# A change to a kernel

A Trainium2 kernel in raw Bass. Each change is traced through the code before it is run; then its result is given, and at the end why.

## The inputs

The reference program's inputs, by name, type and shape:

~~~text
x: float32 [32, 256, 512]
adj: float32 [256, 256]
L0_gnn_wq: float32 [256]
L0_gnn_wk: float32 [256]
L0_gnn_bm: float32 [256]
L1_gnn_W_lang: float32 [512, 512]
L1_gnn_W_grav: float32 [512, 512]
L1_gnn_W_V: float32 [512, 512]
L1_gnn_W_O: float32 [512, 512]
L1_gnn_gate_logit: float32 []
L1_gnn_log_sigma: float32 []
L2_gnn_bias: float32 [512]
L3_gnn_W_lang: float32 [512, 512]
L3_gnn_W_grav: float32 [512, 512]
L3_gnn_W_V: float32 [512, 512]
L3_gnn_W_O: float32 [512, 512]
L3_gnn_gate_logit: float32 []
L3_gnn_log_sigma: float32 []
~~~

## The kernel

This version passes the check below. Parts that the changes do not touch are left out, as marked.

~~~python
from contextlib import ExitStack
import concourse.bass as bass
from concourse import mybir
from concourse.alu_op_type import AluOpType as ALU
F32 = mybir.dt.float32
F32R = mybir.dt.float32r
ACT = mybir.ActivationFunctionType
AX = mybir.AxisListType
P = 128
TILE_ORDER = (2, 1, 0, 3)
U = 512
EPS_LN = 1e-5
EPS_KERNEL = 1e-8
SLOPE = 0.01
DVE_LINKS = 18
def gnn_stack(nc, x, adj, wq, wk, bm, w1l, w1g, w1v, w1o, gate1, sigma1, bias2,
              w3l, w3g, w3v, w3o, gate3, sigma3, out):
    batches, nodes, feats = x.shape
    NT = nodes // P
    FT = feats // P
# ... lines 21 to 24 left out
    with ctx:
        def sbuf(name, shape, dtype=F32):
            return ctx.enter_context(nc.sbuf_tensor(name, shape, dtype))
        def sem(name):
            return ctx.enter_context(nc.semaphore(name))
        def sems(name):
            return [sem(f"{name}{s}") for s in range(2)]
        ident = sbuf("ident", [P, P])
# ... lines 33 to 46 left out
        w_hi = [{k: sbuf(f"w{l}{k}_hi", [P, FT, U], F32R) for k in names} for l in range(2)]
        w_lo = [{k: sbuf(f"w{l}{k}_lo", [P, FT, U], F32R) for k in names} for l in range(2)]
        full = [sbuf(f"full{s}", [P, 8, U]) for s in range(2)]
        X = [f[:, 0:2, :] for f in full]
        CUR = [f[:, 2:4, :] for f in full]
        M = [f[:, 4:8, :] for f in full]
        XS = [sbuf(f"xs{s}", [P, 4, U], F32R) for s in range(2)]
        ZS = [sbuf(f"zs{s}", [P, 8, U], F32R) for s in range(2)]
        VS = [sbuf(f"vs{s}", [P, 4, U], F32R) for s in range(2)]
# ... lines 56 to 75 left out
        psum = [ctx.enter_context(nc.psum_tensor(f"psum{s}", [P, 4, U], F32)) for s in range(2)]
# ... lines 77 to 80 left out
        HTH = [cut(t, 0, 2, nodes) for t in XS]
        HTL = [cut(t, 2, 4, nodes) for t in XS]
        YTH = [cut(t, 2, 4, nodes) for t in ZS]
# ... lines 84 to 86 left out
        ATT = [[f[:, u, :] for u in (6, 7, 7, 5)] for f in full]
        ATH = [[t[:, u, :] for u in range(4)] for t in VS]
        ATL = [[t[:, u, :] for u in (0, 1, 6, 7)] for t in ZS]
        ZH = [[cut(t, 4 * k, 4 * k + 2, nodes) for k in range(2)] for t in ZS]
        ZL = [[cut(t, 4 * k + 2, 4 * k + 4, nodes) for k in range(2)] for t in ZS]
        KTH = [cut(t, 0, 1, nodes) for t in ZS]
        KTL = [cut(t, 1, 2, nodes) for t in ZS]
        def plain(ap):
            return ap.bitcast(F32)
        def halves(row):
            return row.rearrange("p (t m) -> p t m", m=nodes)
# ... lines 98 to 130 left out
        hth_ready = sems("hth_ready")
        htl_ready = sems("htl_ready")
        z_done = sems("z_done")
# ... lines 134 to 139 stand in the diff
        sq_ready = sems("sq_ready")
        rn_ready = sems("rn_ready")
        mat_ready = sems("mat_ready")
# ... lines 143 to 158 left out
        adj_loaded = sem("adj_loaded")
        small_loaded = sem("small_loaded")
        w_loaded = [sem(f"w_loaded{n}") for n in range(8)]
        zeros_ready = sem("zeros_ready")
        ident_ready = sem("ident_ready")
        prep_link = sem("prep_link")
# ... lines 165 to 188 stand in the diff
        w2_full = full[0][:, 5, :].rearrange("p (t m) -> p t m", m=nodes)
        block = ctx.enter_context(nc.Block())
        @block.sync
        def _(sp):
            sp.dma_start(adj_nat, adj.rearrange("(t p) m -> p t m", p=P)).then_inc(adj_loaded, 16)
            for c in range(NT):
                sp.dma_start(adj_rhs[:, c, nodes:nodes + 1],
                             wq[c * P:(c + 1) * P].unsqueeze(1)).then_inc(adj_loaded, 16)
                sp.dma_start(adj_rhs[:, c, nodes + 1:nodes + 2],
                             wk[c * P:(c + 1) * P].unsqueeze(1)).then_inc(adj_loaded, 16)
            for n in range(2):
                src, dst, _, _ = loads[n]
                sp.dma_start(dst, src.rearrange("(t p) d -> p t d", p=P)).then_inc(w_loaded[n], 16)
                if n == 0:
                    sp.dma_start(X[0], x_tiles[:, 0:NT, :]).then_inc(x_loaded[0], 16)
            for c in range(NT):
                sp.dma_start(bm_col[:, c:c + 1],
                             bm[c * P:(c + 1) * P].unsqueeze(1)).then_inc(small_loaded, 16)
            sp.dma_start(bias2_row[:], bias2.unsqueeze(0).to_broadcast([P, U])).then_inc(small_loaded, 16)
            for l, (g, sg) in enumerate(((gate1, sigma1), (gate3, sigma3))):
                sp.dma_start(gate_in[:, l, 0:1], g.unsqueeze(0).to_broadcast([P, 1])).then_inc(small_loaded, 16)
                sp.dma_start(gate_in[:, l, 1:2], sg.unsqueeze(0).to_broadcast([P, 1])).then_inc(small_loaded, 16)
            for n in range(2, 8):
                src, dst, read, reads = loads[n]
                sp.wait_ge(read, reads)
                sp.dma_start(dst, src.rearrange("(t p) d -> p t d", p=P)).then_inc(w_loaded[n], 16)
            def load(s, j):
                sp.dma_start(X[s], x_tiles[:, bass.ds((j * 2 + s) * NT, NT), :]).then_inc(x_loaded[s], 16)
# ... lines 217 to 223 stand in the diff
                    sp.wait_ge(res_ready[s], i * 8 + 2)
                    load(s, i + 1)
                store(0, i)
# ... lines 227 to 229 left out
            for s in range(2):
                sp.wait_ge(stored[s], 16 * TURNS)
        @block.tensor
        def _(pe):
            mm = nc.tensor.matmul
            def product(dst, terms, late=1, wait=None):
                early = [(a[0], a[2]) for a in terms] + [(a[1], a[2]) if late else (a[0], a[3]) for a in terms]
                last = [(a[0], a[3]) if late else (a[1], a[2]) for a in terms]
                for n, (a, b) in enumerate(early):
                    mm(dst, a, b, start=(n == 0), stop=False)
                if wait:
                    pe.wait_ge(*wait)
                for n, (a, b) in enumerate(last):
                    ins = mm(dst, a, b, start=False, stop=(n == len(last) - 1))
                return ins
            def flip(dst, src):
                return mm(dst, src, ident[:], is_transpose=True, start=True, stop=True)
            pe.wait_ge(ident_ready, 1)
            pe.wait_ge(adj_loaded, 16 * 5)
            for c in range(NT):
                for o in range(NT):
                    last = flip(psum[1][:, 3, c * nodes + o * P:c * nodes + (o + 1) * P],
                                adj_nat[:, o, c * P:(c + 1) * P])
# ... lines 253 to 277 stand in the diff
                for t in TILE_ORDER:
                    cols = slice(t * P, (t + 1) * P)
                    product(psum[s][:, t, 0:nodes + 2],
                            [(XH[s][:, c, cols], XL[s][:, c, cols], adj_rhs_hi[:, c, :], adj_rhs_lo[:, c, :])
                             for c in range(NT)],
                            late=0, wait=(xl_ready[s], j + 1) if t == TILE_ORDER[0] else None).then_inc(yt_done[s], 1)
            def k_rows(s, j):
                pe.wait_ge(kmat_ready[s], j + 1)
                for t in range(FT):
                    flip(psum[s][:, 2, t * P:(t + 1) * P], squares(M[s][:, 2, :])[:, t, :])
                flip(psum[s][:, 1, 0:P], M[s][:, 3, 0:P]).then_inc(kb_done[s], 1)
            def aggregate(s, j, tiles, jp=None):
                if jp is not None:
                    pe.wait_ge(res_ready[s], jp * 8 + 7)
                for t in tiles:
                    pe.wait_ge(ath_ready[s], j * 4 + (t + 1))
                    for o, bank in enumerate((3, 0)):
                        for y in (YTH, YTL):
                            mm(psum[s][:, bank, :], y[s][:, t, o * P:(o + 1) * P], ATH[s][t],
                               start=(t == 0 and y is YTH), stop=False)
                    pe.wait_ge(atl_ready[s], j * 4 + (t + 1))
                    for o, bank in enumerate((3, 0)):
                        last = mm(psum[s][:, bank, :], YTH[s][:, t, o * P:(o + 1) * P], ATL[s][t],
                                  start=False, stop=(t == FT - 1))
                        if t == FT - 1:
                            last.then_inc(agg_done[s], 1)
            def softmax_sums(s, j):
                pe.wait_ge(att_sum[s], j * 3 + 3)
                for t in range(FT):
                    last = mm(psum[s][:, 2, t:t + 1], ATT[s][0][:, t * P:(t + 1) * P], ones[:],
                              start=True, stop=True)
                last.then_inc(s_done[s], 1)
            def sum_rows(s, j):
                pe.wait_ge(smat_ready[s], j + 1)
                for t in range(FT):
                    last = flip(psum[s][:, 1, t * P:(t + 1) * P], squares(M[s][:, 3, :])[:, t, :])
                last.then_inc(rb_done[s], 1)
            def transpose_x(s, j, l):
                for h in range(2):
                    for n in range(NT):
                        if h == 0:
                            pe.wait_ge(cur_ready[s], j * 8 + (4 * l + n + 1))
                        for d in range(2):
                            c = (2 * h + d) * P
# ... lines 322 to 367 stand in the diff
                for t in range(4):
                    last = flip(psum[s][:, 0, t * P:(t + 1) * P], squares(M[s][:, 2, :])[:, t, :])
                last.then_inc(bc_done[s], 1)
            def transpose_k(s, j, l, lo_next=None):
# ... lines 372 to 374 left out
                for m in range(NT):
                    for n in range(NT):
                        last = flip(psum[s][:, 3, m * nodes + n * P:m * nodes + (n + 1) * P],
                                    halves(M[s][:, 0, :])[:, n, m * P:(m + 1) * P])
                last.then_inc(kt_done[s], 1)
            def mix_values(s, j, l, lo_next=None):
                pe.wait_ge(kth_ready[s], j * 2 + (l + 1))
                pe.wait_ge(vl_ready[s], j * 4 + (2 * l + 2))
                for n in range(NT):
                    if n == 1 and lo_next is not None:
                        pe.wait_ge(dq_ready[s], lo_next + 1)
                    cols = slice(n * P, (n + 1) * P)
                    product(psum[s][:, n, :],
                            [(KTH[s][:, m, cols], KTL[s][:, m, cols], VH[s][:, m, :], VL[s][:, m, :])
                             for m in range(NT)],
                            late=0, wait=(ktl_ready[s], j * 2 + (l + 1)) if n == 0 else None).then_inc(kv_done[s], 1)
            def layer2(s, j):
                pe.wait_ge(x2h_ready[s], j * 2 + 2)
                for m in range(NT):
                    cols = slice(m * P, (m + 1) * P)
                    product(psum[s][:, 2 + m, :],
                            [(w2_hi[:, n, cols], w2_lo[:, n, cols], XH[s][:, n, :], XL[s][:, n, :])
                             for n in range(NT)],
                            wait=(x2l_ready[s], j * 2 + 2) if m == 0 else None).then_inc(l2_done[s], 1)
            def start():
# ... lines 400 to 467 stand in the diff
                norm_rows(r, j, 1)
                transpose_k(r, j, 1)
# ... lines 470 to 481 left out
            tail(1, e)
        @block.scalar
# ... lines 484 to 497 stand in the diff
                    run(gate_tmp[:, l, 0:1], gate_in[:, l, 0:1], ACT.Exp, scale=-1.0).then_inc(gate_exp, 1)
                    run(inv_s2[l][:], gate_in[:, l, 1:2], ACT.Exp, scale=-2.0).then_inc(gate_exp, 1)
            def split_x(s, j):
                act.wait_ge(x_loaded[s], j * 16 + 16)
                act.wait_ge(v_done[s], j * 4)
                run(XH[s], X[s]).then_inc(xh_ready[s], 1)
            def split_adj_x(s, j):
                for n, t in enumerate(TILE_ORDER):
                    act.wait_ge(yt_done[s], j * 4 + (n + 1))
                    run(YTH[s][:, t, :], psum[s][:, t, 0:nodes]).then_inc(yth_ready[s], 1)
            def softmax_columns(s, j):
                act.wait_ge(dq_ready[s], j + 1)
                run(a_col[s][:], dq[s][:], ACT.Exp)
                run(b_col[s][:], dq[s][:], ACT.Exp, scale=SLOPE).then_inc(cols_exp[s], 1)
            def softmax_row(s, j, row):
                act.wait_ge(rows_ready[s], j * 2 + (row + 1))
                run(M[s][:, 1 - row, :], M[s][:, 1 - row, :], ACT.Exp,
                    scale=(SLOPE - 1.0, 1.0 - SLOPE)[row]).then_inc(rows_exp[s], 1)
# ... lines 516 to 523 left out
            def split_att(s, j, t):
# ... lines 525 to 527 left out
                run(ATH[s][t], ATT[s][t]).then_inc(ath_ready[s], 1)
            def sum_row(s, j):
                act.wait_ge(rb_done[s], j + 1)
                run(M[s][:, 0, :], psum[s][:, 1, :]).then_inc(rrow_ready[s], 1)
            def relu_rows(s, j):
                for o in range(NT):
                    act.wait_ge(scaled_ready[s], j * 2 + (o + 1))
                    run(M[s][:, 1 + o, :], M[s][:, 1 + o, :], ACT.Relu,
                        bias=bm_col[:, o:o + 1]).then_inc(relu_ready[s], 1)
            def split_xt(s, j, l):
                for h in range(2):
                    act.wait_ge(ht_done[s], j * 4 + (2 * l + h + 1))
                    run(XH[s][:, h, :], psum[s][:, 1 + h, :]).then_inc(hth_ready[s], 1)
            def split_z(s, j, l, kind, part):
# ... lines 542 to 547 stand in the diff
            def sq_row(s, j, l):
                act.wait_ge(bc_done[s], j * 2 + (l + 1))
                run(M[s][:, 3, 0:nodes], psum[s][:, 0, nodes:2 * nodes]).then_inc(sqrow_ready[s], 1)
            def gauss(s, j, l):
                m = halves(M[s][:, 1, :])
                for n in range(NT):
                    act.wait_ge(dist_ready[s], j * 4 + (2 * l + n + 1))
                    run(m[:, n, :], m[:, n, :], ACT.Exp, scale=inv_s2[l][:],
                        bias=gbias[s][:, n:n + 1]).then_inc(gauss_ready[s], 1)
            def split_kt(s, j, l):
                act.wait_ge(kt_done[s], j * 2 + (l + 1))
                run(ZS[s][:, 0, :], psum[s][:, 3, :]).then_inc(kth_ready[s], 1)
            def split_x2(s, j):
                for n in range(NT):
                    act.wait_ge(cur_ready[s], j * 8 + (2 + n + 1))
                    run(XH[s][:, n, :], CUR[s][:, n, :]).then_inc(x2h_ready[s], 1)
            def attention_start(s, j):
                softmax_row(s, j, 0)
                low_slope(s, j, 0)
                softmax_row(s, j, 1)
                low_slope(s, j, 1)
                split_att(s, j, 0)
                split_att(s, j, 1)
            def attention_end(s, j):
                for t in (2, 3):
                    low_slope(s, j, t)
# ... lines 574 to 597 stand in the diff
                sq_row(r, jr, 0)
# ... lines 599 to 608 stand in the diff
            def seam_slot(s, js, l, r, jr, jn):
                if jr is not None:
# ... lines 611 to 614 left out
                    gauss(r, jr, 1)
                split_z(s, js, l, 0, 0)
# ... lines 617 to 632 stand in the diff
                split_v(s, js, l, 0)
                split_v(s, js, l, 1)
# ... lines 635 to 653 left out
        def _(dve):
            tt = nc.vector.tensor_tensor
            ts = nc.vector.tensor_scalar
            stt = nc.vector.scalar_tensor_tensor
# ... lines 658 to 662 left out
            def low(dst, src, hi):
                return tt(dst, src, plain(hi), ALU.subtract)
# ... lines 665 to 677 left out
            low(adj_rhs_lo[:], adj_rhs, adj_rhs_hi[:]).then_inc(adj_prep, 1)
            def prepare_adj():
                nc.vector.tensor_copy(adj_off[:], adj_nat)
                link(tt(w2_full, adj_nat, adj_nat, ALU.mult))
                for t in range(NT):
                    blk = slice(t * P, (t + 1) * P)
                    tt(w2_full[:, t, blk], w2_full[:, t, blk], ident[:], ALU.add)
                    link(tt(scratch[t], adj_nat[:, t, blk], ident[:], ALU.mult))
                    link(tt(adj_off[:, t, blk], adj_nat[:, t, blk], scratch[t], ALU.subtract))
                link(nc.vector.tensor_copy(w2_hi[:], w2_full))
                low(w2_lo[:], w2_full, w2_hi[:])
            def prepare_gates():
                dve.wait_ge(gate_exp, 4)
                for l in range(2):
                    link(ts(gate_tmp[:, l, 1:2], gate_tmp[:, l, 0:1], 1.0, None, ALU.add))
# ... lines 693 to 706 stand in the diff
                    ins = nc.vector.bn_stats(stats[s][:, n, :], CUR[s][:, n, :])
                ins.then_inc(stats_ready[s], 1)
                dve.wait_ge(stats_ready[s], j * 4 + (layer + 1))
                nc.vector.tensor_copy(count[s][:], stats[s][:, 0, 0:1])
                for n in range(NT):
                    ins = nc.vector.bn_aggr(mv[s][:, n, :], stats[s][:, n, :])
                ins.then_inc(mean_ready[s], 1)
                dve.wait_ge(mean_ready[s], j * 4 + (layer + 1))
                ts(veps[s][:], mv[s][:, :, 1], EPS_LN, None, ALU.add).then_inc(var_ready[s], 1)
            def normalise(s, j, layer):
                dve.wait_ge(rstd_ready[s], j * 4 + (layer + 1))
                for n in range(NT):
                    ins = ts(CUR[s][:, n, :], CUR[s][:, n, :], mv[s][:, n, 0:1], rstd[s][:, n:n + 1],
                             ALU.subtract, ALU.mult)
                    ins.then_inc(cur_ready[s], 1)
            def split_adj_x(s, j):
                def lo(n):
# ... lines 724 to 753 left out
            def sum_squares(s, j):
                dve.wait_ge(s_done[s], j + 1)
                own(s, j, nc.vector.reciprocal(rsum[s][:], psum[s][:, 2, 0:FT]))
                nc.vector.tensor_copy(squares(M[s][:, 3, :]),
                                      rsum[s][:].unsqueeze(2).to_broadcast([P, FT, P])).then_inc(smat_ready[s], 1)
            def scale_agg(s, j):
                dve.wait_ge(rrow_ready[s], j + 1)
                for o, bank in enumerate((3, 0)):
                    dve.wait_ge(agg_done[s], j * 2 + (o + 1))
                    tt(M[s][:, 1 + o, :], psum[s][:, bank, :], M[s][:, 0, :],
                       ALU.mult).then_inc(scaled_ready[s], 1)
            def add_x(s, j):
                dve.wait_ge(stored[s], j * 16)
                for o in range(NT):
                    dve.wait_ge(relu_ready[s], j * 2 + (o + 1))
                    ins = tt(CUR[s][:, o, :], M[s][:, 1 + o, :], X[s][:, o, :], ALU.add)
                    ins.then_inc(res_ready[s], 1)
            def split_xt(s, j, l):
                for h in range(2):
                    dve.wait_ge(hth_ready[s], j * 4 + (2 * l + h + 1))
                    low(XL[s][:, h, :], psum[s][:, 1 + h, :], XH[s][:, h, :]).then_inc(htl_ready[s], 1)
            def split_z(s, j, l, kind, part):
                dve.wait_ge(zh_ready[s], j * 8 + (4 * l + 2 * kind + part + 1))
                low(ZS[s][:, 4 * kind + 2 + part, :], psum[s][:, (3, 0, 1, 2)[2 * kind + part], :],
                    ZS[s][:, 4 * kind + part, :]).then_inc(zl_ready[s], 1)
            def split_v(s, j, l, n):
# ... lines 780 to 786 stand in the diff
                        1.0, 0.0, ALU.mult, ALU.add, diag[s][:, 0, n:n + 1])
                own(s, j, ins)
                ts(sq_l[s][:], diag[s][:, 0, :], EPS_KERNEL ** 2, None, ALU.max)
            def cosine_start(s):
# ... lines 791 to 797 stand in the diff
                        1.0, 0.0, ALU.mult, ALU.add, diag[s][:, 1, n:n + 1])
                own(s, j, ins)
                own(s, j, ts(rnq[s][:, 1, :], diag[s][:, 1, :], -0.5, None, ALU.mult))
                ts(gbias[s][:], rnq[s][:, 1, :], inv_s2[l][:], None, ALU.mult).then_inc(sq_ready[s], 1)
            def norm_squares(s, j, l):
                dve.wait_ge(rn_ready[s], j * 2 + (l + 1))
                nc.vector.tensor_copy(
                    squares(M[s][:, 2, :]),
                    rnq[s][:].rearrange("p a b -> p (a b)").unsqueeze(2).to_broadcast([P, 4, P])
                ).then_inc(mat_ready[s], 1)
            def kernel_rows(s, j, l):
                dve.wait_ge(sqrow_ready[s], j * 2 + (l + 1))
                for n in range(NT):
                    tt(halves(M[s][:, 1, :])[:, n, :], halves(psum[s][:, 1, :])[:, n, :],
                       M[s][:, 3, 0:nodes], ALU.add).then_inc(dist_ready[s], 1)
                m = halves(M[s][:, 0, :])
                dve.wait_ge(masked_ready[s], j * 2 + (l + 1))
                for n in range(NT):
                    ins = stt(m[:, n, :], psum[s][:, 0, 0:nodes], rnq[s][:, 0, n:n + 1], m[:, n, :],
                              ALU.mult, ALU.mult, accum_out=deg[s][:, 0, n:n + 1])
                ins.then_inc(cos_ready[s], 1)
            def kernel_mix(s, j, l):
                dve.wait_ge(cos_ready[s], j * 2 + (l + 1))
                m, g = halves(M[s][:, 0, :]), halves(M[s][:, 1, :])
                for n in range(NT):
                    dve.wait_ge(gauss_ready[s], j * 4 + (2 * l + n + 1))
                    ins = stt(g[:, n, :], g[:, n, :], 1.0, adj_off[:, n, :], ALU.min, ALU.mult,
# ... lines 825 to 831 left out
                for n in range(NT):
                    ins = stt(m[:, n, :], m[:, n, :], coef[s][:, n:n + 1], g[:, n, :], ALU.mult, ALU.add)
                ins.then_inc(k_ready[s], 1)
            def split_kt(s, j, l):
                dve.wait_ge(kth_ready[s], j * 2 + (l + 1))
                low(ZS[s][:, 1, :], psum[s][:, 3, :], ZS[s][:, 0, :]).then_inc(ktl_ready[s], 1)
            def add_kv(s, j, l, n):
                dve.wait_ge(kv_done[s], j * 4 + (2 * l + n + 1))
                stt(CUR[s][:, n, :], psum[s][:, n, :], rdeg[s][:, 1, n:n + 1], CUR[s][:, n, :],
                    ALU.mult, ALU.add).then_inc(res_ready[s], 1)
            def split_x2(s, j):
                for n in range(NT):
                    dve.wait_ge(x2h_ready[s], j * 2 + (n + 1))
                    low(XL[s][:, n, :], CUR[s][:, n, :], XH[s][:, n, :]).then_inc(x2l_ready[s], 1)
            def add_bias2(s, j):
                for m in range(NT):
# ... lines 848 to 877 stand in the diff
                kernel_rows(r, jr, 0)
                kernel_mix(r, jr, 0)
# ... lines 880 to 893 stand in the diff
                normalise(r, jr, 2)
                gauss_start(s, js, l)
# ... lines 896 to 901 left out
            def seam_slot(s, js, l, r, jr, jn):
# ... lines 903 to 905 left out
                split_z(s, js, l, 0, 0)
# ... lines 907 to 909 left out
                split_z(s, js, l, 0, 1)
                if jn is not None:
                    softmax_args(r, jn)
                if jr is not None:
# ... lines 914 to 919 stand in the diff
                    attention(r, jn, 0)
                    attention(r, jn, 1)
                if jr is not None:
                    add_kv(r, jr, 1, 1)
# ... lines 924 to 930 stand in the diff
                    attention(r, jn, 2)
                    attention(r, jn, 3)
                    split_att(r, jn, 2)
# ... lines 934 to 940 stand in the diff
                squares_l(s, js, l)
                if jn is not None:
# ... lines 943 to 978 left out
        def _(pool):
# ... lines 980 to 1053 left out
~~~

## The check

Each version is built for the chip and then run in the instruction-level simulator with its race detector on. The run must end, and the outputs must be finite and agree with the reference within bounds. A version can fail by a data race, a semaphore race, a deadlock, NaN or inf, wrong values, a read of memory that it has not written, or a refusal by the build. The simulator fills memory that was never written with NaN and refuses most reads of bytes that still belong to an earlier tile.

## Change 1, to the kernel above

~~~diff
--- before.py
+++ after.py
@@ -134,6 +134,8 @@
         zh_ready = sems("zh_ready")
         zl_ready = sems("zl_ready")
         gram_done = sems("gram_done")
+        gram_copied = sems("gram_copied")
+        sym_done = sems("sym_done")
         v_done = sems("v_done")
         vh_ready = sems("vh_ready")
         vl_ready = sems("vl_ready")
@@ -165,24 +167,34 @@
         prep_pe = sem("prep_pe")
         prep_hi = sem("prep_hi")
         prep_out = sem("prep_out")
-        wv_rounded = sem("wv_rounded")
-        wv_split = sem("wv_split")
+        w_rounded = sem("w_rounded")
+        w_split = sem("w_split")
+        mirror_pe = sem("mirror_pe")
+        mirror_out = sem("mirror_out")
         gate_exp = sem("gate_exp")
         adj_t_done = sem("adj_t_done")
         adj_prep = sem("adj_prep")
-        jobs = [("l", 0), ("o", 0), ("vo", 0), ("g", 0), ("l", 1), ("o", 1), ("vo", 1), ("g", 1)]
+        jobs = [("l", 0), ("g", 0), ("o", 0), ("vo", 0), ("l", 1), ("g", 1), ("o", 1), ("vo", 1)]
         nat_a, nat_b = full[1][:, 0:4, :], full[1][:, 4:8, :]
-        nat = {"l": nat_a, "o": nat_a, "g": nat_b}
-        loads = [(w1l, nat_a, None, 0), (w1v, nat_b, None, 0), (w1o, nat_a, prep_pe, 4), (w1g, nat_b, wv_split, 2),
-                 (w3l, nat_a, prep_pe, 8), (w3v, nat_b, prep_pe, 16), (w3o, nat_a, prep_pe, 20),
-                 (w3g, nat_b, wv_split, 4)]
-        load_of_job = {0: 0, 1: 2, 3: 3, 4: 4, 5: 6, 7: 7}
-        load_of_wv = (1, 5)
-        wv_hi, wv_lo = XS[1], VS[1]
+        nat_o = nat_a
+        loads = [(w1l, nat_a, None, 0), (w1g, nat_b, None, 0), (w1o, nat_a, w_split, 2), (w1v, nat_b, w_split, 4),
+                 (w3l, nat_a, prep_pe, 12), (w3g, nat_b, w_split, 6), (w3o, nat_a, w_split, 8),
+                 (w3v, nat_b, w_split, 10)]
+        load_of_job = {2: 2, 6: 6}
+        parts = [("l", 0), ("g", 1), ("v", 3), ("l", 4), ("g", 5), ("v", 7)]
+        part_nat = {"l": nat_a, "g": nat_b, "v": nat_b}
+        part_hi = {"l": ZS[1][:, 0:4, :], "g": XS[1], "v": XS[1]}
+        part_lo = {"l": ZS[1][:, 4:8, :], "g": VS[1], "v": VS[1]}
+        part_free = (0, 0, 8, 16, 16, 24)
+        split_of_job = {0: 2, 1: 4, 3: 6, 4: 8, 5: 10, 7: 12}
         hi_of = {(k, l): w_hi[l][k] for l in range(2) for k in names}
         lo_of = {(k, l): w_lo[l][k] for l in range(2) for k in names}
         for l in range(2):
             hi_of["o", l], lo_of["o", l] = ZS[1][:, 0:4, :], ZS[1][:, 4:8, :]
+        DIAG_SLOT = ((3, 1), (1, 0), (2, 0), (3, 0))
+        def diag_hi(t, d):
+            a, b = DIAG_SLOT[d]
+            return t[:, a, b * P:(b + 1) * P]
         adj_nat = full[0][:, 2, :].rearrange("p (t m) -> p t m", m=nodes)
         adj_rhs = full[0][:, 3:5, 0:nodes + 2]
         scratch = [full[0][:, 3 + t, U - P:U] for t in range(NT)]
@@ -217,7 +229,7 @@
             def store(s, j):
                 sp.wait_ge(cur_ready[s], j * 8 + 8)
                 sp.dma_start(out_tiles[:, bass.ds((j * 2 + s) * NT, NT), :], CUR[s]).then_inc(stored[s], 16)
-            sp.wait_ge(prep_pe, 24)
+            sp.wait_ge(prep_pe, 28)
             load(1, 0)
             with sp.Fori(0, TURNS - 1) as i:
                 for s in range(2):
@@ -253,25 +265,40 @@
             last.then_inc(adj_t_done, 1)
             def prepare(q):
                 kind, l = jobs[q]
-                if kind == "vo":
-                    pe.wait_ge(prep_out, 4 * q)
-                    pe.wait_ge(wv_split, 2 * l + 2)
+                if kind == "o":
+                    pe.wait_ge(w_loaded[load_of_job[q]], 16)
                 else:
-                    pe.wait_ge(w_loaded[load_of_job[q]], 16)
+                    if kind == "vo":
+                        pe.wait_ge(prep_out, 4 * q)
+                    pe.wait_ge(w_split, split_of_job[q])
                 for t in range(FT):
                     dst = psum[1][:, t, :]
                     if q:
                         pe.wait_ge(prep_out, 4 * (q - 1) + t + 1)
+                        if t:
+                            pe.wait_ge(mirror_out, 3 * (q // 4 * 2 + min(q % 4, 2) - 1) + t)
                     elif t == 3:
                         pe.wait_ge(adj_prep, 1)
                     cols = slice(t * P, (t + 1) * P)
                     if kind == "vo":
-                        last = product(dst, [(wv_hi[:, e, cols], wv_lo[:, e, cols],
-                                              hi_of["o", l][:, e, :], lo_of["o", l][:, e, :]) for e in range(FT)])
+                        a, c = (part_hi["v"], part_lo["v"]), (hi_of["o", l], lo_of["o", l])
+                        last = product(dst, [(a[0][:, e, cols], a[1][:, e, cols], c[0][:, e, :], c[1][:, e, :])
+                                             for e in range(FT)])
+                    elif kind == "o":
+                        for e in range(FT):
+                            last = flip(dst[:, e * P:(e + 1) * P], nat_o[:, e, cols])
                     else:
-                        for e in range(FT):
-                            last = flip(dst[:, e * P:(e + 1) * P], nat[kind][:, e, cols])
+                        hi, lo, rest = part_hi[kind], part_lo[kind], slice(t * P, U)
+                        last = product(dst[:, rest], [(hi[:, e, cols], lo[:, e, cols], hi[:, e, rest], lo[:, e, rest])
+                                                      for e in range(FT)])
                     last.then_inc(prep_pe, 1)
+            def mirror(q):
+                kind, l = jobs[q]
+                for t in range(1, FT):
+                    pe.wait_ge(prep_out, 4 * q + t + 1)
+                    for e in range(t):
+                        last = flip(psum[1][:, t, e * P:(e + 1) * P], plain(hi_of[kind, l][:, e, t * P:(t + 1) * P]))
+                    last.then_inc(mirror_pe, 1)
             def adj_x(s, j):
                 pe.wait_ge(xh_ready[s], j + 1)
                 pe.wait_ge(cos_ready[s], j * 2)
@@ -322,46 +349,62 @@
                             last = flip(psum[s][:, 1 + h, d * nodes + n * P:d * nodes + (n + 1) * P],
                                         CUR[s][:, n, c:c + P])
                     last.then_inc(ht_done[s], 1)
-            def project(s, j, l, kind, e):
-                bank = (3, 0, 1, 2)[2 * kind + e // 2]
-                dst = psum[s][:, bank, (e % 2) * nodes:(e % 2 + 1) * nodes]
+            def project_bank(s, kind, e):
+                return psum[s][:, (3, 0, 1, 2)[2 * kind + e // 2], (e % 2) * nodes:(e % 2 + 1) * nodes]
+            def project_hi(s, j, l, kind, es):
                 wh, wl = w_hi[l]["lg"[kind]], w_lo[l]["lg"[kind]]
-                cols = slice(e * P, (e + 1) * P)
-                first = kind == 0 and e == 0
-                for h in range(2):
-                    if first:
-                        pe.wait_ge(hth_ready[s], j * 4 + (2 * l + h + 1))
-                    for d in (2 * h, 2 * h + 1):
-                        mm(dst, wh[:, d, cols], HTH[s][:, d, :], start=(d == 0), stop=False)
-                        mm(dst, wl[:, d, cols], HTH[s][:, d, :], start=False, stop=False)
-                for h in range(2):
-                    if first:
-                        pe.wait_ge(htl_ready[s], j * 4 + (2 * l + h + 1))
-                    for d in (2 * h, 2 * h + 1):
-                        last = mm(dst, wh[:, d, cols], HTL[s][:, d, :], start=False, stop=(d == FT - 1))
-                if e % 2:
-                    last.then_inc(z_done[s], 1)
-            def gram(s, j, l, kind, n):
-                if n == 0:
-                    pe.wait_ge(zl_ready[s], j * 8 + (4 * l + 2 * kind + 1))
-                    pe.wait_ge(zh_ready[s], j * 8 + (4 * l + 2 * kind + 2))
-                zh, zl = ZH[s][kind], ZL[s][kind]
-                cols = slice(n * P, (n + 1) * P)
-                hi = [(zh[:, e, cols], zh[:, e, :]) for e in range(FT)]
-                lo = [p for e in range(FT) for p in ((zh[:, e, cols], zl[:, e, :]), (zl[:, e, cols], zh[:, e, :]))]
-                for i, (a, b) in enumerate(hi + lo):
-                    if n == 0 and i == len(hi):
-                        pe.wait_ge(zl_ready[s], j * 8 + (4 * l + 2 * kind + 2))
-                    last = mm(psum[s][:, (3, 1)[kind], n * nodes:(n + 1) * nodes], a, b,
-                              start=(i == 0), stop=(i == 3 * FT - 1))
-                if n == NT - 1:
-                    last.then_inc(gram_done[s], 1)
-            def values(s, j, l, n):
+                for e in es:
+                    cols = slice(e * P, (e + 1) * P)
+                    for d in range(e + 1):
+                        if kind == 0 and d == e and e % 2 == 0:
+                            pe.wait_ge(hth_ready[s], j * 4 + (2 * l + e // 2 + 1))
+                        top = diag_hi(wl, d) if d == e else wh[:, d, cols]
+                        mm(project_bank(s, kind, e), top, HTH[s][:, d, :], start=(d == 0 and e % 2 == 0), stop=False)
+                        mm(project_bank(s, kind, e), wl[:, d, cols], HTH[s][:, d, :], start=False, stop=False)
+            def project_lo(s, j, l, kind, es):
+                wh = w_hi[l]["lg"[kind]]
+                for e in es:
+                    cols = slice(e * P, (e + 1) * P)
+                    for d in range(FT):
+                        if kind == 0 and e == 0 and d % 2 == 0:
+                            pe.wait_ge(htl_ready[s], j * 4 + (2 * l + d // 2 + 1))
+                        last = mm(project_bank(s, kind, e), wh[:, d, cols], HTL[s][:, d, :], start=False,
+                                  stop=(e % 2 == 1 and d == FT - 1))
+                last.then_inc(z_done[s], 1)
+            def gram(s, j, l, kind):
+                pe.wait_ge(zl_ready[s], j * 8 + (4 * l + 2 * kind + 1))
+                pe.wait_ge(zh_ready[s], j * 8 + (4 * l + 2 * kind + 2))
+                bank = psum[s][:, (3, 1)[kind], :]
+                for y in (ZH[s][kind], ZL[s][kind]):
+                    for e in range(FT):
+                        if y is ZL[s][kind] and e == 2:
+                            pe.wait_ge(zl_ready[s], j * 8 + (4 * l + 2 * kind + 2))
+                        for n in range(NT):
+                            last = mm(halves(bank)[:, n, :], y[:, e, n * P:(n + 1) * P], HTH[s][:, e, :],
+                                      start=(y is ZH[s][kind] and e == 0 and n == 0),
+                                      stop=(y is ZL[s][kind] and e == FT - 1 and n == NT - 1))
+                last.then_inc(gram_done[s], 1)
+            def symmetrise(s, j, l, kind):
+                pe.wait_ge(gram_copied[s], j * 4 + (2 * l + kind + 1))
+                bank, half = halves(psum[s][:, (3, 1)[kind], :]), halves(M[s][:, (1, 3)[kind], :])
+                for n in range(NT):
+                    for m in range(NT):
+                        last = mm(bank[:, n, m * P:(m + 1) * P], half[:, m, n * P:(n + 1) * P], ident[:],
+                                  is_transpose=True, start=False, stop=(n == NT - 1 and m == NT - 1),
+                                  skip_group_check=True)
+                last.then_inc(sym_done[s], 1)
+            def values_terms(s, l, n):
                 cols = slice(n * P, (n + 1) * P)
                 wh, wl = w_hi[l]["vo"], w_lo[l]["vo"]
-                product(psum[s][:, 2 * n, :],
-                        [(HTH[s][:, d, cols], HTL[s][:, d, cols], wh[:, d, :], wl[:, d, :])
-                         for d in range(FT)]).then_inc(v_done[s], 1)
+                return [(HTH[s][:, d, cols], HTL[s][:, d, cols], wh[:, d, :], wl[:, d, :]) for d in range(FT)]
+            def values_head(s, l, n):
+                for i, (xh, xl, wh, wl) in enumerate(values_terms(s, l, n)):
+                    mm(psum[s][:, 2 * n, :], xh, wh, start=(i == 0), stop=False)
+                    mm(psum[s][:, 2 * n, :], xh, wl, start=False, stop=False)
+            def values_tail(s, l, n):
+                for i, (xh, xl, wh, wl) in enumerate(values_terms(s, l, n)):
+                    last = mm(psum[s][:, 2 * n, :], xl, wh, start=False, stop=(i == FT - 1))
+                last.then_inc(v_done[s], 1)
             def norm_rows(s, j, l):
                 pe.wait_ge(mat_ready[s], j * 2 + (l + 1))
                 pe.wait_ge(vl_ready[s], j * 4 + (2 * l + 1))
@@ -400,68 +443,78 @@
                 prepare(0)
                 pe.wait_ge(adj_prep, 1)
                 adj_x(0, 0)
+                mirror(0)
                 prepare(1)
                 k_rows(0, 0)
+                mirror(1)
                 prepare(2)
                 prepare(3)
+                aggregate(0, 0, (0, 1, 2, 3))
                 prepare(4)
-                aggregate(0, 0, (0, 1, 2, 3))
+                softmax_sums(0, 0)
+                mirror(4)
                 prepare(5)
-                softmax_sums(0, 0)
                 sum_rows(0, 0)
+                mirror(5)
                 prepare(6)
                 prepare(7)
                 transpose_x(0, 0, 0)
             def middle_slot(s, js, l, r, jr):
                 norm_rows(r, jr, 0)
-                for e in range(FT):
-                    project(s, js, l, 0, e)
+                project_hi(s, js, l, 0, (0, 1, 2, 3))
+                project_lo(s, js, l, 0, (0, 1))
+                project_lo(s, js, l, 0, (2, 3))
+                project_hi(s, js, l, 1, (0, 1))
+                project_lo(s, js, l, 1, (0, 1))
                 transpose_k(r, jr, 0)
-                project(s, js, l, 1, 0)
+                project_hi(s, js, l, 1, (2, 3))
+                project_lo(s, js, l, 1, (2, 3))
                 mix_values(r, jr, 0)
-                for e in range(1, FT):
-                    project(s, js, l, 1, e)
-                gram(s, js, l, 0, 0)
-                gram(s, js, l, 0, 1)
+                gram(s, js, l, 0)
+                gram(s, js, l, 1)
+                symmetrise(s, js, l, 0)
+                values_head(s, l, 0)
                 layer2(r, jr)
-                gram(s, js, l, 1, 0)
-                gram(s, js, l, 1, 1)
-                values(s, js, l, 0)
+                symmetrise(s, js, l, 1)
+                values_tail(s, l, 0)
+                values_head(s, l, 1)
                 transpose_x(r, jr, 1)
-                values(s, js, l, 1)
+                values_tail(s, l, 1)
             def seam_slot(s, js, l, r, jr, jn):
                 if jr is not None:
                     norm_rows(r, jr, 1)
-                for e in range(3):
-                    project(s, js, l, 0, e)
+                project_hi(s, js, l, 0, (0, 1, 2, 3))
+                project_lo(s, js, l, 0, (0, 1))
                 if jr is None:
                     pe.wait_ge(prep_out, 4 * len(jobs))
                 if jn is not None:
                     adj_x(r, jn)
-                project(s, js, l, 0, 3)
-                project(s, js, l, 1, 0)
+                project_lo(s, js, l, 0, (2, 3))
+                project_hi(s, js, l, 1, (0, 1))
+                project_lo(s, js, l, 1, (0, 1))
                 if jn is not None:
                     k_rows(r, jn)
                 if jr is not None:
                     transpose_k(r, jr, 1, jn)
-                project(s, js, l, 1, 1)
+                project_hi(s, js, l, 1, (2, 3))
+                project_lo(s, js, l, 1, (2, 3))
                 if jr is not None:
                     mix_values(r, jr, 1, jn)
-                project(s, js, l, 1, 2)
-                project(s, js, l, 1, 3)
                 if jn is not None:
                     aggregate(r, jn, (0, 1), jr)
-                gram(s, js, l, 0, 0)
+                gram(s, js, l, 0)
                 if jn is not None:
                     aggregate(r, jn, (2, 3))
                     softmax_sums(r, jn)
-                gram(s, js, l, 0, 1)
+                gram(s, js, l, 1)
+                symmetrise(s, js, l, 0)
+                values_head(s, l, 0)
                 if jn is not None:
                     sum_rows(r, jn)
-                gram(s, js, l, 1, 0)
-                gram(s, js, l, 1, 1)
-                values(s, js, l, 0)
-                values(s, js, l, 1)
+                symmetrise(s, js, l, 1)
+                values_tail(s, l, 0)
+                values_head(s, l, 1)
+                values_tail(s, l, 1)
                 if jn is not None:
                     transpose_x(r, jn, 0)
             def tail(r, j):
@@ -484,14 +537,27 @@
         def _(act):
             def run(dst, src, func=ACT.Copy, **kw):
                 return nc.scalar.activation(dst, src, func, **kw)
+            def split_weight(i):
+                kind, n = parts[i]
+                act.wait_ge(w_loaded[n], 16)
+                if part_free[i]:
+                    act.wait_ge(prep_pe, part_free[i])
+                for h in range(2):
+                    part = slice(2 * h, 2 * h + 2)
+                    run(part_hi[kind][:, part, :], part_nat[kind][:, part, :]).then_inc(w_rounded, 1)
             def prepare(q, tiles=range(FT)):
+                hi, lo = hi_of[jobs[q]], lo_of[jobs[q]]
                 for t in tiles:
                     act.wait_ge(prep_pe, 4 * q + t + 1)
-                    run(hi_of[jobs[q]][:, t, :], psum[1][:, t, :]).then_inc(prep_hi, 1)
-            def round_wv(l):
-                act.wait_ge(w_loaded[load_of_wv[l]], 16)
-                for h in range(2):
-                    run(wv_hi[:, 2 * h:2 * h + 2, :], nat_b[:, 2 * h:2 * h + 2, :]).then_inc(wv_rounded, 1)
+                    if jobs[q][0] in "lg":
+                        run(diag_hi(lo, t), psum[1][:, t, t * P:(t + 1) * P], scale=0.5)
+                        run(hi[:, t, t * P:U], psum[1][:, t, t * P:U]).then_inc(prep_hi, 1)
+                    else:
+                        run(hi[:, t, :], psum[1][:, t, :]).then_inc(prep_hi, 1)
+            def mirror(q):
+                for t in range(1, FT):
+                    act.wait_ge(mirror_pe, 3 * (q // 4 * 2 + q % 4) + t)
+                    run(hi_of[jobs[q]][:, t, 0:t * P], psum[1][:, t, 0:t * P]).then_inc(mirror_out, 1)
             def gates():
                 act.wait_ge(small_loaded, 16 * 7)
                 for l in range(2):
@@ -542,6 +608,9 @@
                 act.wait_ge(z_done[s], j * 8 + (4 * l + 2 * kind + part + 1))
                 run(ZS[s][:, 4 * kind + part, :],
                     psum[s][:, (3, 0, 1, 2)[2 * kind + part], :]).then_inc(zh_ready[s], 1)
+            def copy_gram(s, j, l, kind):
+                act.wait_ge(gram_done[s], j * 4 + (2 * l + kind + 1))
+                run(M[s][:, (1, 3)[kind], :], psum[s][:, (3, 1)[kind], :]).then_inc(gram_copied[s], 1)
             def split_v(s, j, l, n):
                 act.wait_ge(v_done[s], j * 4 + (2 * l + n + 1))
                 run(VH[s][:, n, :], psum[s][:, 2 * n, :]).then_inc(vh_ready[s], 1)
@@ -574,24 +643,31 @@
                 for t in (2, 3):
                     split_att(s, j, t)
             def start():
+                split_weight(0)
                 split_x(0, 0)
                 prepare(0)
-                round_wv(0)
+                split_weight(1)
                 split_adj_x(0, 0)
+                mirror(0)
                 prepare(1)
+                softmax_columns(0, 0)
+                split_weight(2)
+                mirror(1)
+                prepare(2)
+                attention_start(0, 0)
+                attention_end(0, 0)
+                prepare(3)
+                split_weight(3)
                 gates()
-                softmax_columns(0, 0)
-                attention_start(0, 0)
-                prepare(2, (0, 1))
-                attention_end(0, 0)
-                prepare(2, (2, 3))
-                prepare(3)
                 prepare(4)
-                round_wv(1)
+                split_weight(4)
+                mirror(4)
                 prepare(5)
                 sum_row(0, 0)
+                mirror(5)
+                split_weight(5)
+                prepare(6)
                 relu_rows(0, 0)
-                prepare(6)
                 prepare(7)
                 split_xt(0, 0, 0)
             def middle_slot(s, js, l, r, jr):
@@ -599,10 +675,12 @@
                 gauss(r, jr, 0)
                 split_z(s, js, l, 0, 0)
                 split_z(s, js, l, 0, 1)
+                split_z(s, js, l, 1, 0)
                 split_kt(r, jr, 0)
-                split_z(s, js, l, 1, 0)
+                split_z(s, js, l, 1, 1)
+                copy_gram(s, js, l, 0)
+                copy_gram(s, js, l, 1)
                 split_x2(r, jr)
-                split_z(s, js, l, 1, 1)
                 split_v(s, js, l, 0)
                 split_xt(r, jr, 1)
                 split_v(s, js, l, 1)
@@ -617,16 +695,18 @@
                 if jn is not None:
                     split_adj_x(r, jn)
                 split_z(s, js, l, 0, 1)
+                split_z(s, js, l, 1, 0)
                 if jn is not None:
                     softmax_columns(r, jn)
                 if jr is not None:
                     split_kt(r, jr, 1)
                 if jn is not None:
                     attention_start(r, jn)
-                split_z(s, js, l, 1, 0)
+                split_z(s, js, l, 1, 1)
                 if jn is not None:
                     attention_end(r, jn)
-                split_z(s, js, l, 1, 1)
+                copy_gram(s, js, l, 0)
+                copy_gram(s, js, l, 1)
                 if jn is not None:
                     sum_row(r, jn)
                     relu_rows(r, jn)
@@ -693,14 +773,25 @@
                     link(nc.vector.reciprocal(mix[l][:, 0:1], gate_tmp[:, l, 1:2]))
                     link(ts(mix[l][:, 1:2], mix[l][:, 0:1], -1.0, 1.0, ALU.mult, ALU.add))
             def prepare(q, tiles=range(FT)):
+                hi, lo = hi_of[jobs[q]], lo_of[jobs[q]]
                 for t in tiles:
                     dve.wait_ge(prep_hi, 4 * q + t + 1)
-                    low(lo_of[jobs[q]][:, t, :], psum[1][:, t, :], hi_of[jobs[q]][:, t, :]).then_inc(prep_out, 1)
-            def split_wv(l):
+                    if jobs[q][0] in "lg":
+                        own_cols, rest = slice(t * P, (t + 1) * P), slice((t + 1) * P, U)
+                        ins = stt(lo[:, t, own_cols], psum[1][:, t, own_cols], 0.5, plain(diag_hi(lo, t)),
+                                  ALU.mult, ALU.subtract)
+                        if t < FT - 1:
+                            ins = low(lo[:, t, rest], psum[1][:, t, rest], hi[:, t, rest])
+                    else:
+                        ins = low(lo[:, t, :], psum[1][:, t, :], hi[:, t, :])
+                    ins.then_inc(prep_out, 1)
+            def split_weight(i):
+                kind, _ = parts[i]
                 for h in range(2):
-                    dve.wait_ge(wv_rounded, 2 * l + h + 1)
+                    dve.wait_ge(w_rounded, 2 * i + h + 1)
                     part = slice(2 * h, 2 * h + 2)
-                    low(wv_lo[:, part, :], nat_b[:, part, :], wv_hi[:, part, :]).then_inc(wv_split, 1)
+                    low(part_lo[kind][:, part, :], part_nat[kind][:, part, :],
+                        part_hi[kind][:, part, :]).then_inc(w_split, 1)
             def norm_stats(s, j, layer):
                 for n in range(NT):
                     dve.wait_ge(res_ready[s], j * 8 + (2 * layer + n + 1))
@@ -780,7 +871,7 @@
                 dve.wait_ge(vh_ready[s], j * 4 + (2 * l + n + 1))
                 low(VL[s][:, n, :], psum[s][:, 2 * n, :], VH[s][:, n, :]).then_inc(vl_ready[s], 1)
             def squares_l(s, j, l):
-                dve.wait_ge(gram_done[s], j * 4 + (2 * l + 1))
+                dve.wait_ge(sym_done[s], j * 4 + (2 * l + 1))
                 for n in range(NT):
                     ins = nc.vector.tensor_tensor_reduce(
                         squares(M[s][:, 2, :])[:, n, :], psum[s][:, 3, n * (nodes + P):n * (nodes + P) + P], ident[:],
@@ -791,7 +882,7 @@
                 stt(halves(M[s][:, 0, :]), halves(psum[s][:, 3, :]), 0.0, adj_off[:], ALU.max,
                     ALU.mult).then_inc(masked_ready[s], 1)
             def gauss_start(s, j, l):
-                dve.wait_ge(gram_done[s], j * 4 + (2 * l + 2))
+                dve.wait_ge(sym_done[s], j * 4 + (2 * l + 2))
                 for n in range(NT):
                     ins = nc.vector.tensor_tensor_reduce(
                         squares(M[s][:, 2, :])[:, 2 + n, :], psum[s][:, 1, n * (nodes + P):n * (nodes + P) + P], ident[:],
@@ -848,30 +939,34 @@
                     dve.wait_ge(l2_done[s], j * 2 + (m + 1))
                     tt(CUR[s][:, m, :], psum[s][:, 2 + m, :], bias2_row[:], ALU.add).then_inc(res_ready[s], 1)
             def start():
+                split_weight(0)
                 prepare_adj()
                 prepare(0)
-                split_wv(0)
+                split_weight(1)
                 split_adj_x(0, 0)
                 prepare(1)
                 softmax_args(0, 0)
                 softmax_row(0, 0)
+                split_weight(2)
+                prepare(2)
                 for t in (0, 2):
                     attention(0, 0, t)
                     attention(0, 0, t + 1)
                     split_att(0, 0, t)
                     split_att(0, 0, t + 1)
-                    prepare(2, (t, t + 1))
                 prepare(3)
+                split_weight(3)
+                prepare_gates()
                 prepare(4)
-                prepare_gates()
-                split_wv(1)
+                sum_squares(0, 0)
+                split_weight(4)
                 prepare(5)
-                sum_squares(0, 0)
                 scale_agg(0, 0)
+                split_weight(5)
+                prepare(6)
                 add_x(0, 0)
                 norm_stats(0, 0, 0)
                 normalise(0, 0, 0)
-                prepare(6)
                 prepare(7)
                 split_xt(0, 0, 0)
             def middle_slot(s, js, l, r, jr):
@@ -880,14 +975,14 @@
                 split_v(r, jr, 0, 1)
                 split_z(s, js, l, 0, 0)
                 split_z(s, js, l, 0, 1)
+                split_z(s, js, l, 1, 0)
                 split_kt(r, jr, 0)
+                split_z(s, js, l, 1, 1)
                 add_kv(r, jr, 0, 0)
                 add_kv(r, jr, 0, 1)
                 norm_stats(r, jr, 1)
-                split_z(s, js, l, 1, 0)
                 normalise(r, jr, 1)
                 split_x2(r, jr)
-                split_z(s, js, l, 1, 1)
                 squares_l(s, js, l)
                 add_bias2(r, jr)
                 norm_stats(r, jr, 2)
@@ -914,6 +1009,7 @@
                     split_kt(r, jr, 1)
                 if jn is not None:
                     softmax_row(r, jn)
+                split_z(s, js, l, 1, 0)
                 if jr is not None:
                     add_kv(r, jr, 1, 0)
                 if jn is not None:
@@ -924,7 +1020,7 @@
                 if jn is not None:
                     split_att(r, jn, 0)
                     split_att(r, jn, 1)
-                split_z(s, js, l, 1, 0)
+                split_z(s, js, l, 1, 1)
                 if jr is not None:
                     norm_stats(r, jr, 3)
                 if jn is not None:
@@ -934,7 +1030,6 @@
                     split_att(r, jn, 3)
                 if jr is not None:
                     normalise(r, jr, 3)
-                split_z(s, js, l, 1, 1)
                 if jn is not None:
                     sum_squares(r, jn)
                     scale_agg(r, jn)
~~~

### Trace

1. Hunks in order.
- Semaphores: adds `gram_copied`, `sym_done` (two each), `mirror_pe`, `mirror_out`; renames `wv_*` to `w_rounded`, `w_split`.
- Tables: new `jobs`, `loads`, `parts`, `part_free`, `split_of_job`, `DIAG_SLOT`; they alias full[1], ZS[1], XS[1], VS[1].
- SP: `load(1, 0)` waits `prep_pe` 28.
- PE: `prepare` forms W^T W for l and g, upper blocks only. `mirror`, split `project`, one-group `gram`, `symmetrise` and split `values` are added. Slots are reordered.
- ACT: `split_weight`, diagonal halves, `mirror`, `copy_gram` into M rows 1 and 3, new order.
- DVE: `split_weight`, diagonal low part, `sym_done` waits, new order.

2. Does the algebra hold? `product(dst[:, rest], ...hi[:, e, cols]... hi[:, e, rest])` gives G = W^T W for row block t and columns from t on. The old gram was H W^T W H^T, which is H G H^T. With U the upper blocks and half diagonals, `project_hi` gives U^T Hh and `project_lo` gives G Hl. `gram` multiplies by HTH: Hh U Hh^T + Hl G Hh^T. Adding the transpose gives Hh G Hh^T plus both cross terms; only Hl G Hl^T is dropped, the smallest term. The values agree.

3. Are all weight blocks written before use? `run(hi[:, t, t * P:U])` fills the upper part with the diagonal, and the mirror fills `[:, t, 0:t * P]`. In lo, `project_hi` reads only d <= e and the diagonal slots. The slots (3,1), (1,0), (2,0), (3,0) are all strictly lower blocks, distinct, and no DVE write touches them: t=3 writes only columns 384..511. `stt(... 0.5, plain(diag_hi(lo, t)), MULT, SUBTRACT)` gives G/2 minus its high part. It has one PSUM tensor input, and the destination is SBUF, so it is legal.

4. Staging reuse. Load 2 overwrites nat_a after `w_split` 2 (part 0 consumed). Load 3 overwrites nat_b after 4. Load 4 waits `prep_pe` 12, the end of job 2's flips. Loads 5, 6, 7 wait 6, 8, 10: parts 2, 3, 4 consumed. Part 2 rewrites XS/VS after `prep_pe` 8 (job 1 finished). Parts 3 and 4 wait 16, after job 3 read ZS and XS. Part 5 waits 24, after job 5. The o result enters ZS[1] at jobs 2 and 6, after jobs 0 and 4 in PE order. X[1] is reloaded after 28, when job 6 has read nat_a. Job 7 still reads XS[1], but loading X[1] does not write it. The ACT split into XS[1] follows ACT `prepare(7)`, which waits 32.

5. Mirror counters. PE prepare for q=1, t=1..3 waits `mirror_out` 1..3. For q=2,3,4 it is 3+t; q=5 gives 6+t; q=6,7 give 9+t. ACT waits `mirror_pe` t, 3+t, 6+t, 9+t for jobs 0, 1, 4, 5. PE mirror waits `prep_out` 4q+t+1, so DVE has left bank t. Every bank reuse is covered, and bank 0 has no mirror. The first seam reads l=0 weights after `prepare(2)` awaited `mirror_out` 6; the last pair is covered by 12 in `prepare(6)`.

6. Can startup deadlock? PE runs prepare 0, adj_x, mirror 0, prepare 1, k_rows, mirror 1, prepare 2, 3. ACT has split 1 before split_adj_x, then mirror 0 and prepare 1, softmax_columns, split 2, mirror 1. DVE gives `w_split` 4 before split_adj_x and 6 after softmax_row. The latter needs `k_rows`, which PE issues before waiting 6. Later, PE's aggregate precedes prepare 4; attention precedes prepare 3 on both other engines, so it is satisfied. ACT `gates` precedes prepare 4, and DVE's gates do too. `sum_squares` follows DVE prepare 4, as PE's sums do. sum_row follows prepare 5 on ACT and PE; mirror 5 follows it on both. scale_agg precedes split 5; relu follows prepare 6, with add_x after prepare 6. No cycle appears.

7. Do the project banks mix accumulation? e=0 starts bank 3, and e=1 has `start=(d == 0 and e % 2 == 0)` false. Its columns have clear bits, so its first write overwrites, as the Trainium skill's PSUM page describes for disjoint columns. e=2 repeats this in bank 0. Low parts then add. `z_done` rises once per `project_lo`, four per layer, meeting 8j+4l+2kind+part+1. HTH half 1 is awaited at d=e=2, its first use. HTL halves are awaited at d=0 and d=2. Banks 1 and 2, for kind 1, are written only after both HTL waits, so split_xt has left them.

8. `gram` likewise starts once; n=1 columns overwrite on clear bits. It awaits `zl_ready` for part 0 and `zh_ready` for part 1, so bank 3 or 1 has been read. ZL at e=2 has its own wait. HTH survives because the next split awaits `v_done`, which comes later on PE.

9. Would the transpose add? `symmetrise` is fp32 with `start=False`. The PSUM page says that 1- and 2-byte transposes never accumulate, and that an fp32 transpose sets bits; its wording leaves addition to the fp32 form. Gram has set all bits. Output block (n, m) receives half block (m, n) transposed, each once. M and ident are both F32, matching PSUM. `gram_copied` 4j+2l+kind+1 orders the ACT read before it, while `sym_done` orders DVE's reads after it.

10. Are M rows 1 and 3 free? At l=0, add_x has consumed row 1 before cur, transposes and gram. Row 3's flips precede `rb_done` and the same chain. At l=1, the previous kernel has been mixed before layer2. The next writers, `kernel_rows` and `sq_row`, come after both symmetrises, through the gauss_start and norm-row chain. Pool's lines are left out.

11. Slot cycles. Middle: ACT copies both grams before `split_x2`. PE does both grams and symmetrise 0 before `layer2`, and DVE's four split_z precede add_kv. DVE reaches squares_l after split_x2; its wait is already served. ACT split_v 0 needs values_tail 0, after layer2, whose x2 splits are earlier on ACT. Seam: ACT copies come after attention_end; PE's gram 0 is between aggregates and nothing before it needs a copy. sum_rows follows symmetrise 0, and ACT sum_row follows the copies. DVE z(1,1) needs ACT attention_start, which needs attention 0 and 1, already issued on DVE. All advance.

12. Weighing: staging, counters and order close on printed lines. The riskiest new access is the accumulating transpose into banks 3 and 1, closed by `pe.wait_ge(gram_copied[s], ...)` and bits set by gram. Residual risk lies in group checks, accuracy and the omitted Pool lines. The forecast is that the version passes.

Verdict before the run: it passes the check (chance of passing: 82 in 100).

### Result

The version passed the check. It also gave the right result on a Trainium2 chip.

## Why change 1 passed

A near version failed with a data race:

~~~text
PsumBankConflict: PSUM bank conflict (core 0): PE WRITE(psum1) and the earlier Activation READ(psum1) both use PSUM bank 5, partitions 0-31, and nothing orders them: the earlier instruction is Activation instruction #7 and engine PE is only synchronized with Activation instructions through #5.
Prior Instruction I-2486 : ACT Activation out=[dt.float32r@w0l_hi_set+640:[[2048, 128], [1, 384]]] in=[dt.float32@psum1_set+640:[[2048, 128], [1, 384]], 0, 1, 0] func=ActivationFunctionType.Copy  update:S[prep_hi]++1
[cut]
~~~

From that version to this one (the hunks that bear on the fault; 6 others are left out):

~~~diff
--- before.py
+++ after.py
@@ -296,5 +296,5 @@
                 kind, l = jobs[q]
                 for t in range(1, FT):
-                    pe.wait_ge(prep_hi, 4 * q + t)
+                    pe.wait_ge(prep_out, 4 * q + t + 1)
                     for e in range(t):
                         last = flip(psum[1][:, t, e * P:(e + 1) * P], plain(hi_of[kind, l][:, e, t * P:(t + 1) * P]))
~~~

The easiest place to break was `mirror(q)`, which writes `psum[1][:, t, 0:t * P]` in a bank whose upper part ACT and DVE have just read. `pe.wait_ge(prep_out, 4 * q + t + 1)` keeps it right. DVE raises `prep_out` for tile t only after its own PSUM reads, and it had first waited `prep_hi` for 4q + t + 1, so both readers are finished.

The near version waited for `prep_hi` at 4q + t. For q=0, t=1 that is 1, which ACT reaches after tile 0. The message names ACT I-2486 reading `psum1_set+640`. Since 640 = 512 + 128, that is tile 1 from column 128 on, with 384 columns: `run(hi[:, t, t * P:U], ...)` at t=1. PE's write to bank 5 was not ordered after it, although the columns are disjoint. The PE instruction is not printed, so it is likely the first flip of `mirror(0)`. The deciding rule is in both the message and the PSUM page: two engines must be ordered per bank and quadrant, not per address. On the chip, that page gives a collision error and wrong read data; the near version's chip behaviour is not run.

The accumulating transpose also holds: `gram_copied` orders ACT's read before it, and `sym_done` orders DVE's reads after it.

The trace in hindsight. The forecast was right. Step 5 decided it: `prep_out` 4q+t+1 means DVE, and therefore ACT, has left bank t. The `mirror_out` values recount to 1..3, 3+t, 6+t and 9+t.

Step 2 is false in "only Hl G Hl^T is dropped": `project_lo` multiplies HTL by `wh` alone, so the weight-low times Hl term is dropped as well; both are low-order products.

Step 8 is false in "the next split awaits `v_done`": after layer 0 the next is `split_x2`, whose printed wait is `cur_ready`, reached only through later work on the values.

Step 9 left open whether an fp32 transpose adds; the correct result on the chip settles it for this use. The group-check and accuracy doubts are settled too. Step 10 rested partly on the left-out Pool lines.

To carry over. When a new PE write returns to a PSUM bank that other engines have just read, recount its wait against the increment that follows the last reader of that same tile, even when the columns are disjoint.
